# A change to a kernel

A Trainium2 kernel in raw Bass. Each change is traced through the code before it is run; then its result is given, and at the end why.

## The inputs

From the reference program:

~~~python
kernel_name = 'mk_macaron_d1_jaxref_r8_9a9d88'
~~~

The reference program's inputs, by name, type and shape:

~~~text
L0_attn_X: float32 [16, 256, 256]
L0_attn_Wq: float32 [256, 512]
L0_attn_Wk: float32 [256, 256]
L0_attn_Wv: float32 [256, 256]
L0_attn_Wo: float32 [512, 256]
L0_ffn_w_norm: float32 [256]
L0_ffn_w_router: float32 [256, 32]
L0_ffn_w_gate: float32 [32, 256, 176]
L0_ffn_w_up: float32 [32, 256, 176]
L0_ffn_w_down: float32 [32, 176, 256]
L0_ffn_sw_gate: float32 [256, 704]
L0_ffn_sw_up: float32 [256, 704]
L0_ffn_sw_down: float32 [704, 256]
L0_ffn_w_shared_gate: float32 [256, 1]
~~~

## The kernel

This version passes the check below. Parts that the changes do not touch are left out, as marked.

~~~python
from contextlib import ExitStack
import numpy as np
import concourse.bass as bass
from concourse import mybir
ACT = mybir.ActivationFunctionType
ALU = mybir.AluOpType
AX = mybir.AxisListType
F32 = mybir.dt.float32
F32R = mybir.dt.float32r
BF16 = mybir.dt.bfloat16
I32 = mybir.dt.int32
U32 = mybir.dt.uint32
NT = 32
NB = 8
D = 256
E = 32
F = 176
FS = 704
ROW = 264
TRASH = 4096
WEC = 1216
WSC = 1408
class Queue:
    def __init__(self, sem, tokens):
        self.sem, self.tokens, self.items, self.count, self.seen = sem, tokens, [], 0, {}
    def wait(self, keys):
        for key in keys:
            sem, value = self.tokens[key]
            if self.seen.get(sem, 0) < value:
                self.items.append((sem, value))
                self.seen[sem] = value
    def __call__(self, build, wait=(), done=None):
        self.wait(wait)
        if done is None:
            self.items.append((build, None, 0))
        else:
            self.count += 1
            self.tokens[done] = (self.sem, self.count)
            self.items.append((build, self.sem, 1))
    def dma(self, build, wait, done, slot):
        self.wait(wait)
        slot[1] += 16
        self.tokens[done] = (slot[0], slot[1])
        self.items.append((build, slot[0], 16))
    def emit(self, engine):
        for item in self.items:
            if len(item) == 2:
                engine.wait_ge(*item)
            else:
                build, sem, step = item
# ... lines 51 to 71 stand in the diff
    sem = lambda name: top.enter_context(nc.semaphore(name))
    PE, DVE, ACTQ, POOL, SP = (Queue(sem("done_" + n), T) for n in ("pe", "dve", "act", "pool", "sp"))
    def slot(name):
# ... lines 75 to 82 stand in the diff
    NF = 2
    rows_d = [dram(f"rows{f}", [TRASH + 128, ROW]) for f in range(NF)]
    acc_d = [[dram(f"acc{f}_{i}", [TRASH + 128, D]) for i in range(2)] for f in range(NF)]
    ht_d = [dram(f"ht{f}", [NB, 128, 2 * 512]) for f in range(NF)]
    sh_d = [dram(f"sh{f}", [4096, D]) for f in range(NF)]
    x2_d = dram("x2", [4096, D])
# ... lines 89 to 95 stand in the diff
    tri = sb("tri", [128, 128], BF16)
    ones = sb("ones", [128, 128], BF16)
    cols = sb("cols", [128, 2])
    wnb = sb("wnb", [128, D])
    wrt = sb("wrt", [128, 2, 64])
    zero = sb("zero", [128, ROW])
    wsh = sb("wsh", [128, 2, WSC], F32R)
    wsl = sb("wsl", [128, 2, WSC], F32R)
    wdh = sb("wdh", [128, 6, D], F32R)
    wdl = sb("wdl", [128, 6, D], F32R)
    sg = sb("sg", [128, NT])
    hf = [sb(f"hf{i}", [128, 2, 512]) for i in range(1)]
# ... lines 108 to 119 stand in the diff
    st = sb("st", [128, 4, 6])
    mv = sb("mv", [128, 4, 2])
    a8 = sb("a8", [128, 2, 4])
    y8 = sb("y8", [128, 2, 4])
# ... lines 124 to 136 left out
    pk = sb("pk", [128, 4, 4])
    am = sb("am", [128, 16, 128], BF16)
    ohx = sb("ohx", [128, 2, 4, 4, 32], BF16)
    lst = sb("lst", [128, 2, 32])
# ... lines 141 to 146 stand in the diff
    gr = [sb(f"gr{i}", [128, ROW]) for i in range(3)]
    gh = [sb(f"gh{i}", [128, 256], F32R) for i in range(2)]
    gl = [sb(f"gl{i}", [128, 256], F32R) for i in range(2)]
    w4 = [sb(f"w4{i}", [128, 4]) for i in range(2)]
    w1 = [sb(f"w1{i}", [128, 1]) for i in range(4)]
    ea = [sb(f"ea{i}", [128, F]) for i in range(2)]
# ... lines 153 to 201 stand in the diff
    load("wsd", stage[:, 2 * WSC:], wsd, "wsd")
    for n, (dst, src) in enumerate([(ident, ident_d), (stagec[0], iota_d), (iotae, iotae_d), (stagec[1], tri_d),
                                    (cols, cols_d)]):
        load("const", dst[:, :], src, "const")
# ... lines 206 to 208 left out
    ACTQ(lambda e: e.activation(wsh[:, :, :].rearrange("p c n -> p (c n)"), stage[:, 0:2 * WSC], ACT.Copy),
         ["ws"], "wsh")
    ACTQ(lambda e: e.activation(wdh[:, :, :].rearrange("p c n -> p (c n)"), stage[:, 2 * WSC:], ACT.Copy),
# ... lines 212 to 218 left out
    DVE(lambda e: e.tensor_copy(tri[:, :], stagec[1][:, :]), [], "tri")
    DVE.wait(["tri"])
    PE.wait(["const", "wsl", "wdl", "tri"])
    POOL.wait(["const", "tri"])
    SP.wait(["tri", "zero"])
    def zero_rows(key, dst, n, cols_):
        src = zero[:, 0:cols_].unsqueeze(1).to_broadcast([128, n, cols_])
        SP.dma(lambda e: e.dma_start(dst.rearrange("(t p) d -> p t d", p=128), src), [], key, slot("z_" + key))
    def pre(f, b, src):
        i = b % 2
        X_, W_, H_, S_ = xt[i], rw[i], htf[i], sc[i]
# ... lines 230 to 236 stand in the diff
            SP.dma(lambda e: e.dma_start(X_[:, :, :], src["x"][512 * b:512 * b + 512, :].rearrange(
                "(j p) d -> p j d", p=128)), wait, k("x"), slot(f"x{i}"))
        @step(1)
        def _():
# ... lines 241 to 245 left out
            DVE(lambda e: e.tensor_scalar(a8[:, 1, :], mv[:, :, 1], 1.0 + 1e-6, 1e-11, op0=ALU.mult, op1=ALU.add),
# ... lines 247 to 259 left out
        def _():
# ... lines 261 to 279 left out
        def _():
# ... lines 281 to 289 left out
        def _():
# ... lines 291 to 306 left out
        def _():
# ... lines 308 to 323 left out
        def _():
# ... lines 325 to 354 left out
        def _():
# ... lines 356 to 378 left out
        def _():
# ... lines 380 to 388 left out
            else:
                DVE(lambda e: e.tensor_tensor(lst[:, :, :].rearrange("p a n -> p (a n)"), bank[:, 7, 0:64],
                                              lst[:, :, :].rearrange("p a n -> p (a n)"), op=ALU.add),
                    [k("lst"), ("list", f, b - 1)], k("list"))
            R["bank", 7] = [k("list")]
        return steps
    def indices(f):
        def fn():
            k = lambda name: (name, f)
            DVE(lambda e: e.tensor_scalar(ixa[:, :], lst[:, 0, :], 0.0, cols[:, 1:2], op0=ALU.is_equal, op1=ALU.mult),
                [("list", f, NB - 1)], k("ixa"))
            DVE(lambda e: e.scalar_tensor_tensor(ixb[:, :], lst[:, 1, :], 128.0, lst[:, 0, :], op0=ALU.mult,
                                                 op1=ALU.add), [], k("ixb"))
# ... lines 402 to 410 stand in the diff
                   [("ht", f, b)] + free(("hf", 0)), ("hf", f, b), slot("hf0"))
        def split(b):
            i = b % 2
            for c in range(2):
                ACTQ(lambda e, c=c: e.activation(hh[i][:, c, :], hf[0][:, c, :], ACT.Copy),
                     [("hf", f, b)] + free(("hh", i)), ("hh", f, b, c))
                DVE(lambda e, c=c: e.tensor_tensor(hl[i][:, c, :], hf[0][:, c, :], hh[i][:, c, :], op=ALU.subtract),
# ... lines 418 to 430 left out
        def up(b, p):
            def fn():
                i, s3 = p % 2, (6 * b + p) % 3
                k = lambda name: (name, f, b, p)
                S_, H3, L3 = sa[i], ah[s3], al[s3]
                ng = products(b, p, 256 * p, "gate")
                if p < 5:
                    ACTQ(lambda e: e.activation(S_[:, :], bank[:, ng, :], ACT.Silu), [k("gate")] + free(("sa", i)),
                         k("silu"))
                    R["bank", ng] = [k("silu")]
                    nu = products(b, p, 256 * p + 128, "up")
                    DVE(lambda e: e.tensor_tensor(S_[:, :], S_[:, :], bank[:, nu, :], op=ALU.mult),
                        [k("up"), k("silu")], k("a"))
                    R["bank", nu] = [k("a")]
                    ACTQ(lambda e: e.activation(H3[:, :], S_[:, :], ACT.Copy), [k("a")] + free(("ah", s3)), k("ah"))
                    DVE(lambda e: e.tensor_tensor(L3[:, :], S_[:, :], H3[:, :], op=ALU.subtract),
                        [k("ah")] + free(("ah", s3)), k("al"))
                else:
                    ACTQ(lambda e: e.activation(S_[0:64, :], bank[0:64, ng, :], ACT.Silu),
                         [k("gate")] + free(("sa", i)), k("silu"))
                    DVE(lambda e: e.tensor_tensor(S_[0:64, :], S_[0:64, :], bank[64:128, ng, :], op=ALU.mult),
                        [k("silu")], k("a"))
                    R["bank", ng] = [k("a")]
                    ACTQ(lambda e: e.activation(H3[0:64, :], S_[0:64, :], ACT.Copy), [k("a")] + free(("ah", s3)),
                         k("ah"))
                    DVE(lambda e: e.tensor_tensor(H3[64:128, :], S_[0:64, :], H3[0:64, :], op=ALU.subtract),
                        [k("ah")] + free(("ah", s3)), k("al"))
                R["sa", i] = [k("al"), k("ah")]
                if p == 5:
                    R["hh", b % 2] = [k("gate")]
            return fn
        def down(b, p):
            def fn():
                s3 = (6 * b + p) % 3
                H3, L3 = ah[s3], al[s3]
                for j in range(4):
                    o = bank[:, 3 + j // 2, 256 * (j % 2):256 * (j % 2) + 256]
                    tok = slice(128 * j, 128 * j + 128)
                    if p < 5:
                        terms = [(H3[:, tok], wdh[:, p, :]), (H3[:, tok], wdl[:, p, :]), (L3[:, tok], wdh[:, p, :])]
                    else:
                        terms = [(H3[:, tok], wdh[:, 5, :]), (H3[0:64, tok], wdl[0:64, 5, :])]
# ... lines 473 to 495 left out
        def finish(b, j, t, o):
# ... lines 497 to 502 left out
            DVE(lambda e: e.scalar_tensor_tensor(so[j][:, :], o, sg[:, t:t + 1], av[i][:, 0, :], op0=ALU.mult,
                                                 op1=ALU.add), [("down", f, b, 5, j | 1), ("avs", f, t), ("sg", f, b)]
                + free(("so", j)), ("so", f, t))
            R["av", i] = [("so", f, t)]
            SP.dma(lambda e: e.dma_start(sink[128 * t:128 * t + 128, :], so[j][:, :]), [("so", f, t)],
                   ("out", f, t), slot(f"so{j}"))
            R["so", j] = [("out", f, t)]
        def prep(b):
            def fn():
                fetch(b)
                split(b)
            return fn
# ... lines 515 to 530 stand in the diff
            def fn(e):
                i, (lo, hi) = e % 2, PART[n]
                SP.dma(lambda q: q.dma_start(wf[i][:, lo:hi], we[e][:, lo:hi]), free(("wf", i, n)), ("wf", f, e, n),
                       slot(f"wf{i}_{n}"))
# ... lines 535 to 541 stand in the diff
        def split_w(n):
            def fn(e):
                i, (lo, hi) = e % 2, PART[n]
                ACTQ(lambda q: q.activation(wh[i][:, lo:hi], wf[i][:, lo:hi], ACT.Copy),
                     [("wf", f, e, n)] + free(("wh", i, n)), ("wh", f, e, n))
                DVE(lambda q: q.tensor_tensor(wl[i][:, lo:hi], wf[i][:, lo:hi], wh[i][:, lo:hi], op=ALU.subtract),
                    [("wh", f, e, n)] + free(("wh", i, n)), ("wl", f, e, n))
                R["wf", i, n] = [("wl", f, e, n)]
            return fn
        def rows_T(e):
# ... lines 552 to 567 left out
        def gate_up(e):
# ... lines 569 to 578 left out
            ACTQ(lambda q: q.activation(ea[i][:, :], bank[:, GU, 0:F], ACT.Silu), [k("gu")] + free(("ea", i)),
                 k("es"))
            DVE(lambda q: q.tensor_tensor(ea[i][:, :], ea[i][:, :], bank[:, GU, F:2 * F], op=ALU.mult),
                [k("es")], k("ea"))
            R["bank", GU] = [k("ea")]
            R["wh", i, 0] = [k("gu")]
# ... lines 585 to 602 stand in the diff
            terms = []
            for a, w in ((eh, wh), (eh, wl), (el, wh)):
                terms.append((a[i][:, 0:128], w[i][:, 704:960]))
                terms.append((a[i][0:48, 128:256], w[i][0:48, 960:1216]))
            for m, (a, w) in enumerate(terms):
                PE(lambda q, a=a, w=w, m=m: q.matmul(bank[:, YB, 0:256], a, w, start=(m == 0), stop=(m == 5)),
                   [k("el"), ("wl", f, e, 1)] + (free(("bank", YB)) if m == 0 else []), k("y") if m == 5 else None)
            R["eh", i] = [k("y")]
            R["wh", i, 1] = [k("y")]
            ACTQ(lambda q: q.activation(ye[y][:, :], bank[:, YB, 0:256], ACT.Copy, scale=w1[y][:, :]),
                 [k("y"), k("w1")] + free(("ye", y)), k("ye"))
            R["bank", YB] = [k("ye")]
            R["w1", y] = [k("ye")]
            wait = [k("ye")]
            if e >= 2:
                wait.append(("add", f, e - 2))
            else:
                wait += [("acc", f, b) for b in range(NB)] + ["z_acc%d_0" % f, "z_acc%d_1" % f]
            POOL.dma(lambda q: q.indirect_dma_start(acc_d[f][e % 2], bass.IndirectOffsetOnAxis(ap=idx[:, e:e + 1],
                                                                                               axis=0),
                                                    ye[y][:, :], None, compute_op=ALU.add), wait, k("add"),
                     slot(f"add{e % 2}"))
            R["ye", y] = [k("add")]
# ... lines 626 to 640 stand in the diff
            SP.dma(lambda e, a=a: e.dma_start(av[i][:, a, :], acc_d[f][a][128 * t:128 * t + 128, :]),
                   [("adds", f), ("adds0", f)] + free(("av", i)), ("av", f, t, a), slot(f"av{i}_{a}"))
        SP.dma(lambda e: e.dma_start(so[j][:, :], sh_d[f][128 * t:128 * t + 128, :]),
               [("sh", f, t)] + free(("so", j)), ("shl", f, t), slot(f"so{j}"))
        POOL(lambda e: e.tensor_tensor(av[i][:, 0, :], av[i][:, 0, :], av[i][:, 1, :], op=ALU.add),
             [("av", f, t, 0), ("av", f, t, 1)], ("avs", f, t))
        DVE(lambda e: e.tensor_tensor(so[j][:, :], so[j][:, :], av[i][:, 0, :], op=ALU.add),
            [("avs", f, t), ("shl", f, t)], ("sum", f, t))
        R["av", i] = [("sum", f, t)]
# ... lines 650 to 689 stand in the diff
                "(j p) d -> p j d", p=128)), [("sh", 0, t) if partial(n) else ("out", 0, t) for t in (2 * n, 2 * n + 1)]
                + free(("xa", i)), ("xa", n), slot(f"xa{i}"))
            if partial(n):
                for a in range(2):
                    SP.dma(lambda e, a=a: e.dma_start(ax[a][:, :, :], acc_d[0][a][256 * n:256 * n + 256, :].rearrange(
                        "(j p) d -> p j d", p=128)), [("adds", 0), ("adds0", 0)] + free(("ax", a)), ("ax", n, a),
                        slot(f"ax{a}"))
        def norm(n):
# ... lines 698 to 729 left out
        def hT(n):
# ... lines 731 to 742 left out
        PASS = [(0, 0), (1, 0), (0, 1)]
        def value(n):
# ... lines 745 to 753 left out
            ACTQ(lambda e: e.activation(vv[i][:, :, :], bank[:, 5, :].rearrange("p (t n) -> p t n", t=2), ACT.Copy),
                 [k("vp")] + free(("vv", i)), k("v"))
            R["bank", 5] = [k("v")]
        def unit(n, u, bk):
            k = lambda name: (name, n, u)
            w, x = (wqh, wql), (hth, htl)
            for h in range(2):
                for m, (a, b, c) in enumerate([(a, b, c) for a, b in PASS for c in range(2)]):
                    PE(lambda e, h=h, m=m, a=a, b=b, c=c: e.matmul(
# ... lines 763 to 769 stand in the diff
                                          op=ALU.mult), [k("qp"), "cs"] + free(("t1", i)), k("t1"))
            DVE(lambda e: e.scalar_tensor_tensor(t2[:, 0, :], P_[:, 1, :], -1.0, sin, op0=ALU.mult, op1=ALU.mult),
                free("t2"), k("t2a"))
            DVE(lambda e: e.tensor_tensor(t2[:, 1, :], P_[:, 0, :], sin, op=ALU.mult), free("t2"), k("t2"))
            R["bank", bk] = [k("t2")]
            POOL(lambda e: e.tensor_tensor(t1[i][:, :, :], t1[i][:, :, :], t2[:, :, :], op=ALU.add), [k("t2")],
                 k("rot"))
            R["t2"] = [k("rot")]
            Q_ = qhl[i]
            DVE(lambda e: e.tensor_copy(Q_[:, 0, :, :], t1[i][:, :, :]), [k("rot")] + free(("qhl", i)), k("qh"))
# ... lines 780 to 788 stand in the diff
            if u == 2:
                i, name, parts = n % 2, "ks", ((0, 32, 0, 32), (32, 96, 0, 64))
                dst = ks[i]
            else:
                i, name, parts = u, "qs", ((0, 64, 0, 64), (64, 96, 0, 32))
                dst = qs[i]
            for lo, hi, a, b in parts:
                SP.dma(lambda e, lo=lo, hi=hi, a=a, b=b: e.dma_start(
                    dst[lo:hi, :, :].rearrange("p h n -> p (h n)").bitcast(F32), src[a:b, :]),
                    [("qk", n, u)] + free((name, i)), ("stk", n, u), slot(f"{name}{i}"))
            R["qk", n % 2, u] = [("stk", n, u)]
        def scores(n, m):
            k = lambda name: (name, n, m)
            g, K_, Q_, P_ = m // 2, ks[n % 2], qs[m // 2], pp[(4 * n + m) % 2]
# ... lines 803 to 822 left out
            for b in range(3):
# ... lines 824 to 827 left out
                POOL(lambda e, v_=v_, pat=pat: e.affine_select(out=v_, in_=v_, pattern=pat, compare_op=ALU.is_ge,
                                                               fill=0.0, base=0, channel_multiplier=-1),
                     [k("exp")], k("p"))
        def pv(n, m):
            k = lambda name: (name, n, m)
            g, V_, P_ = m // 2, vv[n % 2], pp[(4 * n + m) % 2]
            for part in range(2):
                for what in ("y", "s"):
                    for v in range(2):
                        kv = 2 * m + v
                        j = kv % 4
                        if what == "y":
                            q, bk, l = 32 * j, 3, V_[:, part, 32 * kv:32 * kv + 32]
                        else:
                            q, bk, l = 32 * ((j + 2) % 4), 4, onec[:, g, :]
# ... lines 843 to 848 left out
                        else:
                            o = bank[q:q + 32, bk, :].rearrange("p (r n) -> p r n", r=2)[:, :, 128:256]
                            r_ = P_[:, 1, 256 * v:256 * v + 256].rearrange("p (r n) -> p r n", r=2)
                            first = False
                        PE(lambda e, o=o, l=l, r_=r_, first=first, part=part, what=what: e.matmul(
                            o, l, r_, start=first, stop=(part == 1), skip_group_check=True),
# ... lines 855 to 888 stand in the diff
        def scale_y(n, g):
            k = lambda name: (name, n, g)
# ... lines 891 to 957 stand in the diff
        for n, (s, v) in enumerate(DS.values()):
            T["lastd", n] = (s, v)
# ... lines 960 to 992 stand in the diff
            PE.emit(e)
        @block.vector
        def _(e):
            DVE.emit(e)
        @block.scalar
        def _(e):
            ACTQ.emit(e)
        @block.gpsimd
        def _(e):
            POOL.emit(e)
        @block.sync
        def _(e):
            SP.emit(e)
            for s, value in DS.values():
                e.wait_ge(s, value)
    top.close()
def layouts(inputs):
# ... lines 1010 to 1033 left out
    wqkv = np.concatenate([u.transpose(0, 2, 1).reshape(D, 256) for u in units] + [g["L0_attn_Wv"]], 1)
    wqkv = wqkv.reshape(2, 128, 1024).transpose(1, 0, 2).reshape(128, -1)
    wo = g["L0_attn_Wo"].reshape(2, 4, 2, 32, D).transpose(1, 3, 0, 2, 4).reshape(128, 4 * D)
    p = np.arange(128)
    tri = (p[:, None] < p[None, :]).astype(f32)
# ... lines 1039 to 1053 left out
def kernel(**inputs):
# ... lines 1055 to 1058 left out
    for name, a in layouts(inputs).items():
        a = np.ascontiguousarray(a)
        arrays[f"in_{name}_dram"] = a
        args.append(nc.dram_tensor(f"in_{name}_dram", a.shape, mybir.dt.from_np(a.dtype), kind="ExternalInput").ap())
# ... lines 1063 to 1066 left out
~~~

## The check

Each version is built for the chip and then run in the instruction-level simulator with its race detector on. The run must end, and the outputs must be finite and agree with the reference within bounds. A version can fail by a data race, a semaphore race, a deadlock, NaN or inf, wrong values, a read of memory that it has not written, or a refusal by the build. The simulator fills memory that was never written with NaN and refuses most reads of bytes that still belong to an earlier tile.

## Change 1, to the kernel above

~~~diff
--- before.py
+++ after.py
@@ -51,21 +51,20 @@
                 ins = build(engine)
                 if sem is not None:
                     ins.then_inc(sem, step)
-def merge(*lists):
-    tagged = []
-    for n, steps in enumerate(lists):
-        total = sum(w for w, _ in steps) or 1.0
-        at = 0.0
-        for w, fn in steps:
-            tagged.append(((at + 0.5 * w) / total, n, len(tagged), w, fn))
-            at += w
-    tagged.sort(key=lambda s: s[:3])
-    return [(w, fn) for _, _, _, w, fn in tagged]
-def run(steps):
-    for _, fn in steps:
-        fn()
+def schedule(timed, filler):
+    timed = sorted(((due, n, cost, fn) for n, (due, cost, fn) in enumerate(timed)), key=lambda x: x[:2])
+    now, order, f = 0.0, [], 0
+    for due, _, cost, fn in timed:
+        while now < due and f < len(filler) and filler[f][0] < due:
+            start, c, g = filler[f]
+            now = max(now, start) + c
+            order.append(g)
+            f += 1
+        now = max(now, due if cost else now) + cost
+        order.append(fn)
+    return order + [g for _, _, g in filler[f:]]
 def macaron_kernel(nc, X, ws, wsd, we, wr, wnorm, wqkv, wo, ident_d, iota_d, iotae_d, tri_d, cols_d,
-                   sel_d, cs_d, out):
+                   sel_d, cs_d, out, only=None, F0=4.0, PP=12.5, E0=140.0, EP=3.8, A0=270.0, AP_=17.2, QW=200.0):
     T, R, DS = {}, {}, {}
     top = ExitStack()
     bank = top.enter_context(nc.psum_tensor("banks", [128, 8, 512], F32))
@@ -75,8 +74,6 @@
         if name not in DS:
             DS[name] = [sem("dma_" + name), 0]
         return DS[name]
-    def alloc(ctx):
-        return lambda name, shape, dt=F32: ctx.enter_context(nc.sbuf_tensor(name, shape, dt))
     def free(res):
         return R.get(res, [])
     dram = lambda name, shape: nc.dram_tensor("d_" + name, shape, F32, kind="Internal").ap()
@@ -89,7 +86,15 @@
     qk_d = [[dram(f"qk{i}_{u}", [2 * 32 * 8 * 256]) for u in range(3)] for i in range(2)]
     sm_d = [dram(f"sm{i}", [2, 4, 512]) for i in range(2)]
     rc_d = [dram(f"rc{i}", [2, 4096]) for i in range(2)]
-    sb = alloc(top)
+    class Region:
+        def __init__(self, base):
+            self.base = self.at = base
+        def __call__(self, name, shape, dt=F32):
+            size = int(np.prod(shape[1:])) * (2 if dt == BF16 else 4)
+            t = nc.alloc_sbuf_tensor_at(name, shape, dt, offset=self.at)
+            self.at += (size + 31) // 32 * 32
+            return t
+    sb = Region((nc.sbuf_base + 31) // 32 * 32)
     ident = sb("ident", [128, 128])
     iota = sb("iota", [128, 128], BF16)
     iotae = sb("iotae", [128, 32])
@@ -108,12 +113,12 @@
     hh = [sb(f"hh{i}", [128, 2, 512], F32R) for i in range(2)]
     hl = [sb(f"hl{i}", [128, 2, 512], F32R) for i in range(2)]
     sa = [sb(f"sa{i}", [128, 512]) for i in range(2)]
+    so = [sb(f"so{i}", [128, D]) for i in range(4)]
+    av = [sb(f"av{i}", [128, 2, D]) for i in range(2)]
+    base_b = sb.at
     ah = [sb(f"ah{i}", [128, 512], F32R) for i in range(3)]
     al = [sb(f"al{i}", [128, 512], F32R) for i in range(3)]
-    so = [sb(f"so{i}", [128, D]) for i in range(4)]
-    av = [sb(f"av{i}", [128, 2, D]) for i in range(2)]
-    fctx = ExitStack()
-    sb = alloc(fctx)
+    base_c = sb.at
     xt = [sb(f"xt{i}", [128, 4, D]) for i in range(2)]
     rw = [sb(f"rw{i}", [128, 4, ROW]) for i in range(2)]
     htf = [sb(f"htf{i}", [128, 2, 512]) for i in range(2)]
@@ -141,6 +146,8 @@
     ixa = sb("ixa", [128, 32])
     ixb = sb("ixb", [128, 32])
     idx = sb("idx", [128, 32], U32)
+    base_d = max(sb.at, base_c + 36864)
+    sb = Region(base_d)
     wf = [sb(f"wf{i}", [128, WEC]) for i in range(2)]
     wh = [sb(f"wh{i}", [128, WEC], F32R) for i in range(2)]
     wl = [sb(f"wl{i}", [128, WEC], F32R) for i in range(2)]
@@ -153,49 +160,53 @@
     eh = [sb(f"eh{i}", [128, 256], F32R) for i in range(2)]
     el = [sb(f"el{i}", [128, 256], F32R) for i in range(2)]
     ye = [sb(f"ye{i}", [128, D]) for i in range(4)]
-    fctx.close()
-    wctx = ExitStack()
-    stage = alloc(wctx)("stage", [128, 2 * WSC + 6 * D])
-    stagec = [alloc(wctx)(f"stagec{i}", [128, 128]) for i in range(2)]
-    wctx.close()
-    actx = ExitStack()
-    sb = alloc(actx)
+    base_e = max(sb.at, base_d + 45056)
+    sb = Region(base_b)
+    yu = [[sb(f"yu{i}_{g}", [128, 512]) for g in range(2)] for i in range(2)]
+    sm = sb("sm", [128, 512])
+    rcb = sb("rcb", [16, 512], F32R)
+    assert sb.at <= base_c
+    sb = Region(base_c)
     wqh = sb("wqh", [128, 2, 1024], F32R)
     wql = sb("wql", [128, 2, 1024], F32R)
+    qhl = [sb(f"qhl{i}", [128, 2, 2, 256], F32R) for i in range(2)]
+    t1 = [sb(f"t1{i}", [128, 2, 256]) for i in range(2)]
+    t2 = sb("t2", [128, 2, 256])
+    hn = sb("hn", [128, 2, D])
+    hth = sb("hth", [128, 2, 256], F32R)
+    htl = sb("htl", [128, 2, 256], F32R)
+    assert sb.at <= base_d
+    sb = Region(base_d)
+    ks = [sb(f"ks{i}", [96, 8, 256], F32R) for i in range(2)]
+    qs = [sb(f"qs{i}", [96, 8, 256], F32R) for i in range(2)]
+    xa = [sb(f"xa{i}", [128, 2, D]) for i in range(4)]
+    ax = [sb(f"ax{i}", [128, 2, D]) for i in range(2)]
+    assert sb.at <= base_e
+    sb = Region(base_e)
     woh = sb("woh", [128, 4, D], F32R)
     wol = sb("wol", [128, 4, D], F32R)
-    with ExitStack() as wctx:
-        astage = alloc(wctx)("astage", [128, 3072])
-    ks = [sb(f"ks{i}", [96, 8, 256], F32R) for i in range(2)]
-    qs = [sb(f"qs{i}", [96, 8, 256], F32R) for i in range(2)]
     cs = sb("cs", [128, 2, 256])
     selw = sb("selw", [16, 2, 128])
     selr = sb("selr", [16, 2, 128], F32R)
     onec = sb("onec", [128, 2, 32])
-    xa = [sb(f"xa{i}", [128, 2, D]) for i in range(4)]
-    ax = [sb(f"ax{i}", [128, 2, D]) for i in range(2)]
-    hn = sb("hn", [128, 2, D])
-    hth = sb("hth", [128, 2, 256], F32R)
-    htl = sb("htl", [128, 2, 256], F32R)
+    base_g = sb.at
+    vv = [sb(f"vv{i}", [128, 2, 256]) for i in range(2)]
+    pp = [sb(f"pp{i}", [128, 3, 512]) for i in range(2)]
+    yh = [sb(f"yh{i}", [128, 512], F32R) for i in range(2)]
+    yl = [sb(f"yl{i}", [128, 512], F32R) for i in range(2)]
     ast = sb("ast", [128, 2, 6])
     amv = sb("amv", [128, 2, 2])
     a2 = sb("a2", [128, 2])
     y2 = sb("y2", [128, 2])
     t2_ = sb("t2_", [128, 2])
     nm2 = [sb(f"nm2{i}", [128, 2, 2]) for i in range(2)]
-    t1 = [sb(f"t1{i}", [128, 2, 256]) for i in range(2)]
-    t2 = sb("t2", [128, 2, 256])
-    qhl = [sb(f"qhl{i}", [128, 2, 2, 256], F32R) for i in range(2)]
-    vv = [sb(f"vv{i}", [128, 2, 256]) for i in range(2)]
-    pp = [sb(f"pp{i}", [128, 3, 512]) for i in range(2)]
-    yu = [sb(f"yu{i}", [128, 512]) for i in range(2)]
-    yh = [sb(f"yh{i}", [128, 512], F32R) for i in range(2)]
-    yl = [sb(f"yl{i}", [128, 512], F32R) for i in range(2)]
-    sm = sb("sm", [128, 512])
     rc = [sb(f"rc{i}", [128, 32]) for i in range(2)]
     rhl = [sb(f"rhl{i}", [128, 2, 32], F32R) for i in range(2)]
-    rcb = sb("rcb", [16, 512], F32R)
-    actx.close()
+    print("sbuf end", sb.at, nc.sbuf_usable_end)
+    sb = Region(base_g)
+    stage = sb("stage", [128, 2 * WSC + 6 * D])
+    stagec = [sb(f"stagec{i}", [128, 128]) for i in range(2)]
+    astage = Region(base_g)("astage", [128, 3072])
     def load(key, dst, src, name):
         SP.dma(lambda e: e.dma_start(dst, src), [], key, slot(name))
     load("ws", stage[:, 0:2 * WSC], ws, "ws")
@@ -230,7 +241,7 @@
         k = lambda name: (name, f, b)
         steps = []
         def step(w):
-            return lambda fn: steps.append((w, fn))
+            return steps.append
         @step(0.1)
         def _():
             wait = free(("xt", i)) + [(n, f, b) for n in src["ready"] if (n, f, b) in T]
@@ -402,9 +413,9 @@
             DVE(lambda e: e.scalar_tensor_tensor(idx[:, :], ixb[:, :], -1.0, ixa[:, :], op0=ALU.add, op1=ALU.add),
                 [k("ixb")] + free("idx"), k("idx"))
             R["lst"] = [k("idx")]
-        return [(0.1, fn)]
-    def shared(f, held, sink):
-        steps, lag = [], []
+        return fn
+    def shared(f, held, sink, ready):
+        steps = []
         seq = [0]
         def fetch(b):
             SP.dma(lambda e: e.dma_start(hf[0][:, :, :].rearrange("p c n -> p (c n)"), ht_d[f][b]),
@@ -515,16 +526,16 @@
         todo = [(b, p) for b in range(NB) for p in range(6)]
         for n, (b, p) in enumerate(todo):
             if b == 0 and p == 0:
-                steps.append((0.1, prep(0)))
-            steps.append((2.6 if p < 5 else 1.3, up(b, p)))
+                steps.append((ready(0), 0.0, prep(0)))
+            steps.append((ready(b), 2.6 if p < 5 else 1.3, up(b, p)))
             if p == 2 and b + 1 < NB:
-                steps.append((0.0, prep(b + 1)))
+                steps.append((ready(b + 1), 0.0, prep(b + 1)))
             if n >= 2:
-                steps.append((1.3, down(*todo[n - 2])))
-        steps.append((1.3, down(*todo[-2])))
-        steps.append((1.3, down(*todo[-1])))
+                steps.append((0.0, 1.3, down(*todo[n - 2])))
+        steps.append((0.0, 1.3, down(*todo[-2])))
+        steps.append((0.0, 1.3, down(*todo[-1])))
         return steps
-    def experts(f):
+    def experts(f, start, period):
         GU, TT, YB = 5, 6, 7
         PART = ((0, 704), (704, WEC))
         def fetch_w(n):
@@ -535,7 +546,7 @@
             return fn
         def fetch_g(e):
             g = e % 3
-            deps = [("rows", f, b) for b in range(NB)] + ["z_rows"] if e == 0 else []
+            deps = [("rows", f, b) for b in range(NB)] + ["z_rows%d" % f] if e == 0 else []
             POOL.dma(lambda q: q.indirect_dma_start(gr[g][:, :], None, rows_d[f],
                                                     bass.IndirectOffsetOnAxis(ap=idx[:, e:e + 1], axis=0)),
                      [("idx", f)] + deps + free(("gr", g)), ("gr", f, e), slot(f"gr{g}"))
@@ -585,18 +596,18 @@
         def act_T(e):
             i = e % 2
             k = lambda name: (name, f, e)
-            PE(lambda q: q.transpose(bank[:, TT, 256:384], ea[i][:, 0:128], ident[:, :]),
-               [k("ea")] + free(("bank", TT)), k("eT0"))
-            PE(lambda q: q.transpose(bank[0:48, TT, 384:512], ea[i][:, 128:176], ident[:, :]), [], k("eT"))
+            PE(lambda q: q.transpose(bank[:, YB, 256:384], ea[i][:, 0:128], ident[:, :]),
+               [k("ea")] + free(("bank", YB)), k("eT0"))
+            PE(lambda q: q.transpose(bank[0:48, YB, 384:512], ea[i][:, 128:176], ident[:, :]), [], k("eT"))
             R["ea", i] = [k("eT")]
-            ACTQ(lambda q: q.activation(eh[i][:, 0:128], bank[:, TT, 256:384], ACT.Copy), [k("eT")] + free(("eh", i)),
+            ACTQ(lambda q: q.activation(eh[i][:, 0:128], bank[:, YB, 256:384], ACT.Copy), [k("eT")] + free(("eh", i)),
                  k("eh0"))
-            ACTQ(lambda q: q.activation(eh[i][0:48, 128:256], bank[0:48, TT, 384:512], ACT.Copy), [], k("eh"))
-            DVE(lambda q: q.tensor_tensor(el[i][:, 0:128], bank[:, TT, 256:384], eh[i][:, 0:128], op=ALU.subtract),
+            ACTQ(lambda q: q.activation(eh[i][0:48, 128:256], bank[0:48, YB, 384:512], ACT.Copy), [], k("eh"))
+            DVE(lambda q: q.tensor_tensor(el[i][:, 0:128], bank[:, YB, 256:384], eh[i][:, 0:128], op=ALU.subtract),
                 [k("eh")] + free(("eh", i)), k("el0"))
-            DVE(lambda q: q.tensor_tensor(el[i][0:48, 128:256], bank[0:48, TT, 384:512], eh[i][0:48, 128:256],
+            DVE(lambda q: q.tensor_tensor(el[i][0:48, 128:256], bank[0:48, YB, 384:512], eh[i][0:48, 128:256],
                                           op=ALU.subtract), [k("eh")], k("el"))
-            R["bank", TT] = [k("el")]
+            R["bank", YB] = [k("el")]
         def down(e):
             i, y = e % 2, e % 4
             k = lambda name: (name, f, e)
@@ -626,15 +637,9 @@
             if e == E - 1:
                 T["adds", f] = T["add", f, e]
                 T["adds0", f] = T["add", f, e - 1]
-        stages = [(0, 0.0, fetch_w(0)), (1, 0.0, fetch_g), (2, 0.1, split_w(0)), (2, 0.0, fetch_w(1)),
-                  (3, 0.3, rows_T), (4, 0.9, gate_up), (4, 0.1, split_w(1)), (5, 0.3, act_T), (6, 0.7, down)]
-        steps = []
-        for s in range(E + 7):
-            for off, w, fn in reversed(stages):
-                e = s - off
-                if 0 <= e < E:
-                    steps.append((w, lambda fn=fn, e=e: fn(e)))
-        return steps
+        stages = [(-10.5, 0.0, fetch_w(0)), (-7.0, 0.0, fetch_w(1)), (-7.0, 0.0, fetch_g), (-4.0, 0.0, split_w(0)),
+                  (0.0, 0.0, split_w(1)), (0.0, 0.25, rows_T), (2.0, 0.9, gate_up), (4.8, 0.2, act_T), (6.8, 0.6, down)]
+        return [(start + period * e + off, cost, lambda fn=fn, e=e: fn(e)) for e in range(E) for off, cost, fn in stages]
     def combine(f, t, sink):
         i, j = t % 2, t % 4
         for a in range(2):
@@ -650,40 +655,34 @@
         SP.dma(lambda e: e.dma_start(sink[128 * t:128 * t + 128, :], so[j][:, :]), [("sum", f, t)],
                ("out", f, t), slot(f"so{j}"))
         R["so", j] = [("out", f, t)]
-    def ffn(f, src, held, sink, phase_a):
-        sh = shared(f, held, sink)
-        pres = [pre(f, b, src) for b in range(NB)]
-        order = []
-        for s in range(NB + 2):
-            plan = [(s - 2, (7,)), (s - 1, (3,)), (s, (0, 1)), (s - 1, (4,)), (s - 2, (8,)), (s, (2,)), (s - 1, (5, 6))]
-            for b, which in plan:
-                if 0 <= b < NB:
-                    order += [pres[b][x] for x in which]
-        at, cut = 0.0, []
-        total = sum(w for w, _ in sh)
-        bounds = [phase_a / NB * total, (NB - len(held)) / NB * total]
-        parts = [[], [], []]
-        for w, fn in sh:
-            at += w
-            parts[sum(at > x for x in bounds)].append((w, fn))
-        head, body = order[:9], order[9:]
-        return head + merge(body, parts[0]) + indices(f) + merge(experts(f), parts[1]), parts[2]
+    PRE_AT = [(-3.0, 0.0), (0.0, 0.0), (4.3, 0.0), (10.0, 0.9), (11.7, 0.6), (13.2, 0.2), (14.8, 0.0), (20.0, 0.1),
+              (25.0, 1.0)]
+    def ffn(f, src, t0, pre_period, exp_at, exp_period):
+        timed = []
+        for b in range(NB):
+            for (off, cost), fn in zip(PRE_AT, pre(f, b, src)):
+                timed.append((t0 + pre_period * b + off, cost, fn))
+        timed.append((t0 + pre_period * (NB - 1) + 26.5, 0.0, indices(f)))
+        return timed + experts(f, exp_at, exp_period)
     SCALE = 1.0 / (16.0 * 50.0)
-    def attention(partial):
+    def attention(partial, t0, period):
         def prepare():
-            SP.dma(lambda e: e.dma_start(astage[:, 0:2048], wqkv), [], "wqkv", slot("wqkv"))
+            SP.dma(lambda e: e.dma_start(astage[:, 0:2048], wqkv), ["wsl", "wdl", "tri"], "wqkv", slot("wqkv"))
             SP.dma(lambda e: e.dma_start(astage[:, 2048:3072], wo), [], "wo", slot("wo"))
             SP.dma(lambda e: e.dma_start(cs[:, :, :].rearrange("p c n -> p (c n)"), cs_d), [], "cs", slot("cs"))
             SP.dma(lambda e: e.dma_start(selw[:, :, :].rearrange("p c n -> p (c n)"), sel_d), [], "sel", slot("sel"))
-            for name, key, lo, hi, (h_, l_) in (("wqkv", "wq", 0, 2048, (wqh, wql)), ("wo", "wo2", 2048, 3072, (woh, wol))):
-                hv, lv = (x[:, :, :].rearrange("p c n -> p (c n)") for x in (h_, l_))
-                ACTQ(lambda e, hv=hv, lo=lo, hi=hi: e.activation(hv, astage[:, lo:hi], ACT.Copy), [name], key + "h")
-                DVE(lambda e, hv=hv, lv=lv, lo=lo, hi=hi: e.tensor_tensor(lv, astage[:, lo:hi], hv, op=ALU.subtract),
-                    [key + "h"], key + "l")
+            split_weights("wo", "wo2", 2048, 3072, woh, wol, [])
             DVE(lambda e: e.tensor_copy(selr[:, :, :], selw[:, :, :]), ["sel"], "selr")
             DVE(lambda e: e.memset(onec[:, :, :], 0.0), [], "onec0")
             for g in range(2):
                 DVE(lambda e, g=g: e.memset(onec[:, g, g:g + 1], 1.0), ["onec0"], "onec")
+        def prepare_q():
+            split_weights("wqkv", "wq", 0, 2048, wqh, wql, [("list", 0, NB - 1), ("rows", 0, NB - 1), ("acc", 0, NB - 1),
+                                                            ("rows", 0, NB - 2), ("acc", 0, NB - 2)])
+        def split_weights(name, key, lo, hi, h_, l_, wait):
+            hv, lv = (x[:, :, :].rearrange("p c n -> p (c n)") for x in (h_, l_))
+            ACTQ(lambda e: e.activation(hv, astage[:, lo:hi], ACT.Copy), [name] + wait, key + "h")
+            DVE(lambda e: e.tensor_tensor(lv, astage[:, lo:hi], hv, op=ALU.subtract), [key + "h"], key + "l")
         def fetch(n):
             i = n % 4
             SP.dma(lambda e: e.dma_start(xa[i][:, :, :], sh_d[0][256 * n:256 * n + 256, :].rearrange(
@@ -763,7 +762,7 @@
                         bank[:, bk, 256 * h:256 * h + 256], w[a][:, c, 256 * u + 128 * h:256 * u + 128 * h + 128],
                         x[b][:, c, :], start=(m == 0), stop=(m == 5)),
                        [("hl", n), "wql"] + free(("bank", bk)), k("qp"))
-            i = (3 * n + u) % 2
+            i = (3 * n + (u + 1) % 3) % 2
             P_ = bank[:, bk, :].rearrange("p (h n) -> p h n", h=2)
             cos, sin = cs[:, 0, :], cs[:, 1, :]
             DVE(lambda e: e.tensor_tensor(t1[i][:, :, :], P_, cos.unsqueeze(1).to_broadcast([128, 2, 256]),
@@ -780,9 +779,13 @@
             DVE(lambda e: e.tensor_tensor(Q_[:, 1, :, :], t1[i][:, :, :], Q_[:, 0, :, :], op=ALU.subtract),
                 [k("qh")], k("ql"))
             R["t1", i] = [k("ql")]
+        def unit_out(n, u):
+            k = lambda name: (name, n, u)
+            i = (3 * n + (u + 1) % 3) % 2
+            Q_ = qhl[i]
             dst = qk_d[n % 2][u].rearrange("(l h p n) -> p l h n", l=2, h=2, p=128)
             SP.dma(lambda e: e.dma_start(dst, Q_[:, :, :, :].bitcast(F32)), [k("ql")] + free(("qk", n % 2, u)),
-                   k("qk"), slot(f"qk{i}"))
+                   k("qk"), slot(f"qk{u}"))
             R["qhl", i] = [k("qk")]
         def stack(n, u):
             src = qk_d[n % 2][u].rearrange("(d n) -> d n", n=2048)
@@ -855,34 +858,39 @@
                            [k("p"), ("v", n), "onec"] + free(("bank", bk)), k(what))
             R["pp", (4 * n + m) % 2] = [k("s")]
             if m % 2:
-                ACTQ(lambda e: e.activation(yu[g][:, :], bank[:, 3, :], ACT.Copy), [k("y")] + free(("yu", g)),
+                ACTQ(lambda e: e.activation(yu[n % 2][g][:, :], bank[:, 3, :], ACT.Copy), [k("y")] + free(("yu", n % 2, g)),
                      ("yu", n, g))
                 R["bank", 3] = [("yu", n, g)]
             if m == 3:
                 R["vv", n % 2] = [k("y")]
                 ACTQ(lambda e: e.activation(sm[:, :], bank[:, 4, :], ACT.Copy), [k("s")] + free("sm"), ("sm", n))
                 R["bank", 4] = [("sm", n)]
-                i = n % 2
-                for g_ in range(2):
-                    src = sm[g_:128:32, :]
-                    SP.dma(lambda e, g_=g_, src=src: e.dma_start(sm_d[i][g_], src), [("sm", n)] + free(("smd", i)),
-                           ("smd", n), slot("smd"))
-                R["sm"] = [("smd", n)]
-        def recip(n):
+        def sums_out(n):
+            i = n % 2
+            for g in range(2):
+                src = sm[g:128:32, :]
+                SP.dma(lambda e, g=g, src=src: e.dma_start(sm_d[i][g], src), [("sm", n)] + free(("smd", i)),
+                       ("smd", n), slot("smd"))
+            R["sm"] = [("smd", n)]
+        def sums_in(n):
             i = n % 2
             SP.dma(lambda e: e.dma_start(rc[i][:, :], sm_d[i].rearrange("g j (a b) -> (g j a) b", b=32)),
                    [("smd", n)] + free(("rc", i)), ("rcl", n), slot(f"rcl{i}"))
             R["smd", i] = [("rcl", n)]
+        def recip(n):
+            i = n % 2
             DVE(lambda e: e.reciprocal(rc[i][:, :], rc[i][:, :]), [("rcl", n)], ("rc", n))
             DVE(lambda e: e.tensor_copy(rhl[i][:, 0, :], rc[i][:, :]), [("rc", n)] + free(("rhl", i)), ("rh", n))
             DVE(lambda e: e.tensor_tensor(rhl[i][:, 1, :], rc[i][:, :], rhl[i][:, 0, :], op=ALU.subtract),
                 [("rh", n)], ("rl", n))
             R["rc", i] = [("rl", n)]
-        def recip2(n):
+        def recip_out(n):
             i = n % 2
             SP.dma(lambda e: e.dma_start(rc_d[i].rearrange("l (p b) -> p l b", p=128), rhl[i][:, :, :].bitcast(F32)),
                    [("rl", n)] + free(("rcd", i)), ("rcd", n), slot(f"rcd{i}"))
             R["rhl", i] = [("rcd", n)]
+        def recip_in(n):
+            i = n % 2
             SP.dma(lambda e: e.dma_start(rcb[:, :].bitcast(F32), rc_d[i].rearrange("l (r q) -> (l r) q", q=512)),
                    [("rcd", n)] + free("rcb"), ("rcb", n), slot("rcb"))
             R["rcd", i] = [("rcb", n)]
@@ -891,67 +899,50 @@
             bk = 6
             PE(lambda e: e.matmul(bank[:, bk, :], selr[:, g, :], rcb[:, :], start=True, stop=True),
                [("rcb", n), "selr"] + free(("bank", bk)), k("bc"))
-            DVE(lambda e: e.tensor_tensor(yu[g][:, :], yu[g][:, :], bank[:, bk, :], op=ALU.mult),
+            DVE(lambda e: e.tensor_tensor(yu[n % 2][g][:, :], yu[n % 2][g][:, :], bank[:, bk, :], op=ALU.mult),
                 [k("bc"), k("yu")], k("yn"))
             R["bank", bk] = [k("yn")]
-            ACTQ(lambda e: e.activation(yh[g][:, :], yu[g][:, :], ACT.Copy), [k("yn")] + free(("yh", g)), k("yh"))
-            DVE(lambda e: e.tensor_tensor(yl[g][:, :], yu[g][:, :], yh[g][:, :], op=ALU.subtract),
+            ACTQ(lambda e: e.activation(yh[g][:, :], yu[n % 2][g][:, :], ACT.Copy), [k("yn")] + free(("yh", g)), k("yh"))
+            DVE(lambda e: e.tensor_tensor(yl[g][:, :], yu[n % 2][g][:, :], yh[g][:, :], op=ALU.subtract),
                 [k("yh")] + free(("yh", g)), k("yl"))
-            R["yu", g] = [k("yl")]
+            R["yu", n % 2, g] = [k("yl")]
             if g == 1:
                 R["rcb"] = [k("bc")]
-        def project(n):
-            k = lambda name: (name, n)
+        def project(n, t):
             y, w = (yh, yl), (woh, wol)
-            for t in range(2):
-                terms = [(a, b, g, r) for g in range(2) for a, b in PASS for r in range(2)]
-                for m, (a, b, g, r) in enumerate(terms):
-                    PE(lambda e, t=t, m=m, a=a, b=b, g=g, r=r: e.matmul(
-                        bank[:, 7, 256 * t:256 * t + 256], y[b][g][:, 256 * r + 128 * t:256 * r + 128 * t + 128],
-                        w[a][:, 2 * g + r, :], start=(m == 0), stop=(m == 11)),
-                       [("yl", n, g), "wo2l"] + free(("bank", 7)), ("o", n))
+            terms = [(a, b, g, r) for g in range(2) for a, b in PASS for r in range(2)]
+            for m, (a, b, g, r) in enumerate(terms):
+                PE(lambda e, m=m, a=a, b=b, g=g, r=r: e.matmul(
+                    bank[:, 7, 256 * t:256 * t + 256], y[b][g][:, 256 * r + 128 * t:256 * r + 128 * t + 128],
+                    w[a][:, 2 * g + r, :], start=(m == 0), stop=(m == 11)),
+                   [("yl", n, g), "wo2l"] + (free(("bank", 7)) if t == 0 else []), ("o", n))
+            if t == 0:
+                return
             for g in range(2):
                 R["yh", g] = [("o", n)]
             i = n % 4
             DVE(lambda e: e.tensor_tensor(xa[i][:, :, :], xa[i][:, :, :],
                                           bank[:, 7, :].rearrange("p (t n) -> p t n", t=2), op=ALU.add),
-                [("o", n)], ("x2", n))
+                [("o", n), ("hn", n)], ("x2", n))
             R["bank", 7] = [("x2", n)]
+        def out(n):
+            i = n % 4
             SP.dma(lambda e: e.dma_start(x2_d[256 * n:256 * n + 256, :].rearrange("(j p) d -> p j d", p=128),
-                                         xa[i][:, :, :]), [("x2", n), ("hn", n)], ("x2d", n), slot(f"x2{i}"))
+                                         xa[i][:, :, :]), [("x2", n)], ("x2d", n), slot(f"x2{i}"))
             R["xa", i] = [("x2d", n)]
-        B = 16
-        slots = []
-        for s in range(B + 5):
-            steps = []
-            def add(n, fn, *a):
-                if 0 <= n < B:
-                    steps.append((1.0, lambda: fn(n, *a)))
-            add(s - 3, scores, 0)
-            add(s - 1, norm)
-            add(s - 4, scale_y, 0)
-            add(s - 4, scale_y, 1)
-            add(s - 1, hT)
-            add(s - 3, scores, 1)
-            add(s - 3, pv, 0)
-            add(s - 1, unit, 2, 6)
-            add(s - 3, scores, 2)
-            add(s - 3, pv, 1)
-            add(s - 1, unit, 0, 5)
-            add(s - 3, scores, 3)
-            add(s - 3, pv, 2)
-            add(s - 1, unit, 1, 6)
-            add(s - 4, project)
-            add(s, fetch)
-            add(s - 3, pv, 3)
-            add(s - 1, value)
-            add(s - 1, stack, 2)
-            add(s - 3, recip)
-            add(s - 3, recip2)
-            add(s - 2, stack, 0)
-            add(s - 2, stack, 1)
-            slots.append(steps)
-        return prepare, slots
+        S0 = 24.0
+        plan = [(-4.5, 0, fetch), (0.0, 0, norm), (9.0, 0.45, hT), (10.5, 1.3, unit, 2, 6), (12.5, 1.3, unit, 0, 5),
+                (16.0, 1.3, unit, 1, 6), (17.6, 1.3, value), (15.3, 0, unit_out, 2), (18.0, 0, unit_out, 0),
+                (20.0, 0, unit_out, 1), (18.2, 0, stack, 2), (20.6, 0, stack, 0), (22.8, 0, stack, 1)]
+        plan += [(S0 + 4.3 * m, 0.65, scores, m) for m in range(4)]
+        plan += [(S0 + 6.3 + 4.3 * m, 1.45, pv, m) for m in range(4)]
+        P = S0 + 21.5
+        plan += [(P, 0, sums_out), (P + 2.5, 0, sums_in), (P + 4.8, 0, recip), (P + 5.7, 0, recip_out),
+                 (P + 8.0, 0, recip_in), (P + 10.3, 0.22, scale_y, 0), (P + 10.6, 0.22, scale_y, 1),
+                 (P + 13.5, 1.3, project, 0), (P + 15.0, 1.3, project, 1), (P + 17.5, 0, out)]
+        timed = [(t0 + period * n + off, cost, lambda fn=fn, n=n, a=a: fn(n, *a)) for n in range(16)
+                 for off, cost, fn, *a in plan]
+        return prepare, prepare_q, timed
     def settle(queues=(PE, DVE, ACTQ, POOL, SP)):
         for n, q in enumerate(queues):
             T["last", n] = (q.sem, q.count)
@@ -960,33 +951,27 @@
         keys = [("last", n) for n in range(5)] + [("lastd", n) for n in range(len(DS))]
         for q in queues:
             q.wait(keys)
-    zero_rows("z_rows", rows_d[0][TRASH:TRASH + 128, :], 1, ROW)
-    f = 0
-    for a in range(2):
-        lo = 0 if a else TRASH
-        zero_rows(f"z_acc{f}_{a}", acc_d[f][a][lo:, :], (TRASH + 128 - lo) // 128, D)
-    src = {"x": X, "ready": []}
-    steps, tail = ffn(0, src, {7}, sh_d[0], 4)
-    run(steps)
-    run(tail)
-    settle()
-    prepare, slots = attention(lambda n: n < 14)
+    HELD = {7}
+    for f in range(NF):
+        zero_rows(f"z_rows{f}", rows_d[f][TRASH:TRASH + 128, :], 1, ROW)
+        for a in range(2):
+            lo = 0 if a else TRASH
+            zero_rows(f"z_acc{f}_{a}", acc_d[f][a][lo:, :], (TRASH + 128 - lo) // 128, D)
+    prepare, prepare_q, att = attention(lambda n: n < 14, A0, AP_)
     prepare()
-    for sl in slots:
-        run(sl)
+    timed = ffn(0, {"x": X, "ready": []}, F0, PP, E0, EP) + [(QW, 0.0, prepare_q)] + att
+    fill = shared(0, HELD, sh_d[0], lambda b: F0 + PP * b + 17.0)
+    for fn in schedule(timed, fill):
+        fn()
     settle()
     R.clear()
-    src = {"x": x2_d, "ready": []}
-    zero_rows("z_rows1", rows_d[1][TRASH:TRASH + 128, :], 1, ROW)
-    for a in range(2):
-        lo = 0 if a else TRASH
-        zero_rows(f"z_acc1_{a}", acc_d[1][a][lo:, :], (TRASH + 128 - lo) // 128, D)
-    steps, tail = ffn(1, src, {7}, out, 4)
-    run(steps)
-    run(tail[:9])
+    timed = ffn(1, {"x": x2_d, "ready": []}, 0.0, PP, E0, EP)
+    fill = shared(1, HELD, out, lambda b: PP * b + 17.0)
+    order = schedule(timed, fill)
+    for fn in order:
+        fn()
     for t in range(28):
         combine(1, t, out)
-    run(tail[9:])
     with nc.Block() as block:
         @block.tensor
         def _(e):
~~~

### Trace

**1. Diff, hunk by hunk.**
- `merge`/`run` become `schedule(timed, filler)`, which fixes the trace order by due time.
- `alloc`/ExitStack becomes `Region` with explicit offsets.
- `so`, `av` move before `base_b`. yu, sm, rcb overlay ah/al. wqh..htl overlay the pre buffers. ks, qs, xa, ax overlay the expert buffers. stage and astage overlay vv, pp, yh.
- `act_T` moves from bank 6 to bank 7.
- qhl index and slot `qk{u}` change; `unit_out`, `sums_out/in`, `recip_out/in`, `out` become separate steps. `project` is split by t, and `yu` is doubled.
- The settle between the first ffn and attention goes. `prepare` moves to the front and `prepare_q` is placed at 200.

**2. Deadlock or missing token.** `self.tokens[key]` is read when traced, so each wait names an increment already traced. Queues run in trace order, so no cycle can arise. The risk is a KeyError. `fetch_g(0)` is due at 133, and `indices(0)` at 4+87.5+26.5 = 118. `prepare_q` at 200 follows the last pre step (116.5). `fetch(0)` at 265.5 needs `("adds", 0)`, set in down(31) at 140+117.8+6.8 = 264.6. Those hold.

**3. Does filler block 7 finish before "adds" exists?** Block 7 is held, and its finish reads the accumulators. Filler cost: 40·2.6+8·1.3+48·1.3 = 176.8, starting at 21. Timed cost after 21 up to 264.6 is about 20.7 (pre) plus at most 62.4 (experts). So filler done by then is near 161 to 164, leaving at least 12. `down(7,5)`, the last item, comes after 264.6, near 281. The second ffn starts four earlier and still has about 9 left at 264.6. No KeyError on the printed lines.

**4. ah/al under yu, sm, rcb.** ah and al take 6·2048 = 12288 bytes. Four yu, sm and rcb take 8192+2048+2048 = 12288, so the assert holds exactly. The first yu write is in pv(0,1), due 304.6, after all filler (about 281). Its ACT copy waits on a PE token, and the Trainium skill says on its TensorE page that matmuls complete in program order. The reads of ah/al by earlier downs are therefore finished.

**5. Expert region under ks, qs, xa, ax.** Offsets from base_d: wf, wh, wl 0–29184; gr to 32352; gh, gl to 36448; w4, w1 to 36640; ea to 38048; eh to 40096; el to 42144; ye to 46240. On the other side: ks, qs 0–32768; xa0 32768–34816; xa1 to 36864; xa2, xa3 to 40960; ax to 45056. Two `ax` loads wait on `adds` and `adds0`, so all 32 adds, hence all expert reads, are over before them and before every later SP item.

The suspicious one is xa0, loaded before ax: it waits only for `("sh",0,0)` and `("sh",0,1)`, which are old. It overlaps gh[0], gh[1] and part of gl[0], and gate_up(31), due 259.8, reads gh[1]. Can that DMA start first?

**6. What SP has waited for by 265.5.** Before down(6,5) the filler spent is 176.8−16.9−1.3 = 158.6. With 81.0 timed cost before down(30), it starts at 21+158.6+81.0 = 260.6, after gate_up(31) and before down(30). Its results go out to `sh_d`; the store lines are left out, but `finish` issues the same kind of store on SP with a wait on the evacuation. That evacuation waits for PE work issued after gate_up(31)'s matmuls, and PE completes in order. SP then reaches fetch(0) only after gate_up(31) has read gh. The overlap is ordered, though by about one time unit of schedule, and through lines not printed.

**7. pre region under attention.** idx lies near the end of region C and may sit under hn or htl. norm(0) waits for ax, which waits for the last adds, so idx has been used. `prepare_q` overwrites xt and rw (16384 of 16640 bytes) after `list`, `rows` and `acc` of block 7, plus `rows` and `acc` of block 6: both parities of the DMA readers. `list` of block 7 is the last pre step. qhl over htf is written only after PE projections that follow shared block 7, whose input waited on `ht`.

**8. stage, astage, vv, pp.** astage (12288 bytes) sits over stage; its load waits `wsl`, `wdl`, `tri`. vv and pp overwrite astage only after PE waited `wql`; woh/wol are read out at the start on the same queues.

**9. Bank 7.** act_T(e) waits `free(("bank", YB))`, that is `ye(e−1)`; down(e) waits `el(e)`. act_T(e) at 4.8, down(e) at 6.8, act_T(e+1) at 8.6: never interleaved. DVE reads after `eh`, so ACT and DVE do not collide. `project(n,0)` at 59.0 and `project(n,1)` at 60.5 leave bank 7 open between; modulo 17.2 that window is 7.4 to 8.9, holding only pv part 3 (8.8, banks 3 and 4). hT at 9.0 comes after. The second start flag clears bits of a finished group only, as the Trainium skill says of `first_mm` clearing bits, not data.

**10. Attention reuse.** unit order 2, 0, 1 gives i = 3n, 3n+1, 3n+2 mod 2. unit_out(2) at 15.3 precedes unit(1) at 16.0; unit_out(0) at 18.0 and unit_out(1) at 20.0 precede the next block's 27.7 and 29.7. Slot `qk{u}` has one DMA in flight: stack(n,u) waits for it on SP before unit_out(n+1,u).
- sm: sums_out at 45.5, next write 60.4.
- rcb: scale_y at 56.1, next load 70.7.
- xa: out(n) at 63.0, fetch(n+4) at 64.3.
- pp: pv(m) at 30.3 before scores(m+2) at 32.6.
- qs: scores(n,3) at 36.9 before stack(n+1,1) at 40.0.

**11. pre order.** Per period: 8(s−2), 1(s), 5(s−1), 6(s−1), 2(s), 7(s−1), 0(s+1), 3(s), 4(s). Step 7(s−1) still precedes 0(s+1). Now 2(s) falls between 6 and 7 of s−1; the bodies are left out.

**12. Space.** Base 71744, B 12288, C at least 36864, D 46240, E fixed 12544, G about 25600: near 205280 against about 212,800. C's total has unseen tiles, so the sum cannot be closed; they would need to exceed about 12500 bytes.

**13. Weighing.** No fault was followed to an end. The riskiest new access is the xa[0] load over gh[1]; in-order PE completion behind block 6's last down closes it, assuming an SP store. Unseen pre bodies and region C size remain. The forecast is a pass, with a data race as the next possibility.

Verdict before the run: it passes the check (chance of passing: 69 in 100).

### Result

The version passed the check.

## Why change 1 passed

A near version failed with a semaphore race:

~~~text
SemaphoreRace: SP (I-16146) waits for semaphore $148 dma_qk0 >= 16, which can be met by SP (I-16143) (incremented it to 16) and also by SP (I-16144) (incremented it to 32): on hardware the wait may pass after either.
~~~

From that version to this one:

~~~diff
--- before.py
+++ after.py
@@ -763,5 +763,5 @@
                         x[b][:, c, :], start=(m == 0), stop=(m == 5)),
                        [("hl", n), "wql"] + free(("bank", bk)), k("qp"))
-            i = (3 * n + u) % 2
+            i = (3 * n + (u + 1) % 3) % 2
             P_ = bank[:, bk, :].rearrange("p (h n) -> p h n", h=2)
             cos, sin = cs[:, 0, :], cs[:, 1, :]
@@ -782,9 +782,9 @@
         def unit_out(n, u):
             k = lambda name: (name, n, u)
-            i = (3 * n + u) % 2
+            i = (3 * n + (u + 1) % 3) % 2
             Q_ = qhl[i]
             dst = qk_d[n % 2][u].rearrange("(l h p n) -> p l h n", l=2, h=2, p=128)
             SP.dma(lambda e: e.dma_start(dst, Q_[:, :, :, :].bitcast(F32)), [k("ql")] + free(("qk", n % 2, u)),
-                   k("qk"), slot(f"qk{i}"))
+                   k("qk"), slot(f"qk{u}"))
             R["qhl", i] = [k("qk")]
         def stack(n, u):
@@ -933,5 +933,5 @@
         S0 = 24.0
         plan = [(-4.5, 0, fetch), (0.0, 0, norm), (9.0, 0.45, hT), (10.5, 1.3, unit, 2, 6), (12.5, 1.3, unit, 0, 5),
-                (15.0, 1.3, unit, 1, 6), (17.0, 1.3, value), (15.5, 0, unit_out, 2), (18.0, 0, unit_out, 0),
+                (16.0, 1.3, unit, 1, 6), (17.6, 1.3, value), (15.3, 0, unit_out, 2), (18.0, 0, unit_out, 0),
                 (20.0, 0, unit_out, 1), (18.2, 0, stack, 2), (20.6, 0, stack, 0), (22.8, 0, stack, 1)]
         plan += [(S0 + 4.3 * m, 0.65, scores, m) for m in range(4)]
~~~

The easiest place to break was the three unit write-outs per block. In the near version `(3 * n + u) % 2` gives 0, 0, 1 at n = 0 for the trace order u = 2, 0, 1. Units 2 and 0 then shared `qhl[0]` and semaphore `dma_qk0`. `unit_out` 2 (15.5) raised it towards 16 and `unit_out` 0 (18.0) towards 32, both before `stack` 2 (18.2) waited for 16. The message names that: a wait for 16 that either SP DMA can meet. The Trainium skill's DMA page states the rule: two DMAs in flight on one semaphore can fill each other's count.

`slot(f"qk{u}")` gives each unit its own semaphore. SP waits in `stack(n, u)` before `unit_out(n + 1, u)`, so only one DMA is in flight per semaphore.

The buffer needed repair too. In the near version unit 0 (12.5) is traced before `unit_out` 2 sets `R["qhl", i]`, so its wait on that write-out was missing; no message shows this. Now `(3 * n + (u + 1) % 3) % 2` alternates in trace order. Unit 1, which reuses unit 2's buffer, stands at 16.0, after `unit_out` 2 at 15.3; formerly it was 15.0 against 15.5.

The simulator pass proves nothing about timing on a chip.

The trace in hindsight. Step 10 decided it: alternating buffers, and one DMA in flight per `qk{u}`.

- Step 3: filler done "near 161 to 164" is 159.9, since block 1's `prep` waits until 33.5, an idle gap of 1.9. The end "near 281" is about 284 or later; "about 9 left" in the second ffn is 11 or more. The conclusions stand.
- Step 6: timed cost "81.0" is 81.7. "starts at 260.6 ... before down(30)" is false: `down(6,5)` is traced near 264.0, after `down(30)` and before `down(31)` at 264.6. It still precedes `fetch(0)` at 265.5.
- Step 7: the projections do not follow all of shared block 7. `unit(0, 2)` (280.5) is traced before `down(7, 4)` and `down(7, 5)`. It does follow every `up` of block 7, which is all that the argument over `ht` needs.

Steps 6, 7, 11 and 12 leaned on left-out lines. The pass settles that the build accepted the space and that the checker found no race on xa[0] over gh in this run.

To carry over. When a DMA write-out becomes a separately scheduled step, list in trace order which buffer and semaphore each use takes. Check that the release is recorded before the next reuse is traced, and, where a wait counts only the first of two DMAs on a semaphore, that the second DMA's increment is ordered after that wait or after the first's increments.
